# A change to a kernel

A Trainium2 kernel in raw Bass. Each change is traced through the code before it is run; then its result is given, and at the end why.

## The inputs

From the reference program:

~~~python
kernel_name = 'mk_gnn_ffn_d2_gnn_r8_821e35'
~~~

The reference program's inputs, by name, type and shape:

~~~text
x: float32 [6250, 256]
src: int32 [106250]
dst: int32 [106250]
edge_attr_64: float32 [106250, 64]
L0_gnn_W: float32 [256, 256]
L0_gnn_att_src: float32 [4, 64]
L0_gnn_att_dst: float32 [4, 64]
L0_gnn_bias: float32 [256]
L0_ffn_router_w1: float32 [256, 128]
L0_ffn_router_b1: float32 [128]
L0_ffn_router_w2: float32 [128, 6]
L0_ffn_router_b2: float32 [6]
L0_ffn_expert_w1: float32 [6, 256, 256]
L0_ffn_expert_b1: float32 [6, 256]
L0_ffn_expert_w2: float32 [6, 256, 256]
L0_ffn_expert_b2: float32 [6, 256]
L0_ffn_expert_w3: float32 [6, 256, 256]
L0_ffn_expert_b3: float32 [6, 256]
L1_gnn_W1: float32 [256, 320]
L1_gnn_W2: float32 [256, 256]
L1_gnn_att_l: float32 [1, 256]
L1_gnn_att_r: float32 [1, 256]
L1_gnn_bias: float32 [256]
L1_ffn_Wr: float32 [256, 8]
L1_ffn_br: float32 [8]
L1_ffn_W1: float32 [8, 256, 256]
L1_ffn_b1: float32 [8, 256]
L1_ffn_g1: float32 [8, 256]
L1_ffn_be1: float32 [8, 256]
L1_ffn_m1: float32 [8, 256]
L1_ffn_v1: float32 [8, 256]
L1_ffn_W2: float32 [8, 256, 256]
L1_ffn_b2: float32 [8, 256]
L1_ffn_g2: float32 [8, 256]
L1_ffn_be2: float32 [8, 256]
L1_ffn_m2: float32 [8, 256]
L1_ffn_v2: float32 [8, 256]
L1_ffn_Wo: float32 [8, 256, 256]
L1_ffn_bo: float32 [8, 256]
~~~

## The kernel

This version passes the check below. Parts that the changes do not touch are left out, as marked.

~~~python
from contextlib import ExitStack
import numpy as np
import concourse.bass as bass
# ... lines 4 to 9 stand in the diff
P = 128
N = 6250
D = 256
TN = 125
NT = N // TN
E = 106250
EP = 125
EC = E // EP
C = 4
UE = P * C
UNITS = (E + (UE - 1) * NT) // UE
SU = (UNITS + 1) // 2
Q = 2 * C
LOG_UE = 9
EPAD = E + UE
AE = 64
RING = 4
LAG = 3
BODIES = (SU + LAG) // RING
GT = 2
GN = GT * TN
NG = NT // GT
BIG = 1.0e30
# ... lines 33 to 35 left out
HEADS = (4, 1)
SLOPES = (0.2, 0.01)
EXPERTS = (6, 8)
def build(nc, a, out):
    ctx = ExitStack()
    with ctx:
        def sb(name, shape, dt=F32, scope=ctx):
            return scope.enter_context(nc.sbuf_tensor(name, shape, dt))
        sems = {}
        stage = [0]
        def S(name):
            if name not in sems:
                sems[name] = nc.alloc_semaphore(name=f"{name}_{stage[0]}")
            return sems[name]
# ... lines 50 to 54 left out
        def after(eng, name, count):
            if not isinstance(count, int) or count > 0:
                eng.wait_ge(S(name), count)
        def held(eng, name):
            eng.sem_inc(S(name), 1)
        def copy(out_, in_):
# ... lines 61 to 67 stand in the diff
        X = sb("X", [TN, NT, D])
        ident = sb("ident", [P, P])
        iota_n = sb("iota_n", [P, TN])
        nid = sb("nid", [P, NT])
# ... lines 72 to 77 stand in the diff
        aggr = sb("aggr", [TN, 2, 2])
        mv = sb("mv", [TN, NT, 2])
        std = sb("std", [TN, NT])
        rstd = sb("rstd", [TN, NT])
        ad = [sb(f"ad{l}", [TN, NT * HEADS[l]]) for l in (0, 1)]
        mrun = [sb(f"mrun{l}", [TN, NT * HEADS[l]]) for l in (0, 1)]
        ue_bc = sb("ue_bc", [EP, AE])
        with ExitStack() as sc:
            src_t = sb("src_t", [EP, EC], I32, sc)
            dst_t = sb("dst_t", [EP, EC], I32, sc)
# ... lines 88 to 94 stand in the diff
            int_n = sb("int_n", [P, TN], I32, sc)
            int_nid = sb("int_nid", [P, NT], I32, sc)
            int_base = sb("int_base", [P, NT], I32, sc)
            int_u = sb("int_u", [P, 3], I32, sc)
# ... lines 99 to 112 left out
            jf = sb("jf", [P, 3], F32, sc)
# ... lines 114 to 126 left out
            ea_v = a["edge_attr_64"].rearrange("(p c) f -> p c f", p=EP)
            with nc.Block() as block:
                @block.sync
                def _(sp):
                    sp.dma_start(src_t[:, :], a["src"].rearrange("(p c) -> p c", p=EP)).then_inc(S("src_in"), 16)
                    sp.dma_start(dst_t[:, :], a["dst"].rearrange("(p c) -> p c", p=EP)).then_inc(S("dst_in"), 16)
# ... lines 133 to 146 stand in the diff
                    sp.wait_ge(S("pad_out"), 48)
                    sp.wait_ge(S("pack_out"), 32)
                    sp.wait_ge(S("unit_in"), 16)
# ... lines 150 to 152 left out
                def _(pool):
                    nc.gpsimd.memset(ident[:, :], 0.0).then_inc(S("ident_zero"), 1)
                    pool.wait_ge(S("ident_zero"), 1)
                    nc.gpsimd.affine_select(out=ident[:, :], in_=ident[:, :], compare_op=ALU.not_equal, fill=1.0,
                                            base=0, pattern=[[-1, P]], channel_multiplier=1).then_inc(S("ident_set"), 1)
                    nc.gpsimd.iota(int_n[:, :], pattern=[[1, TN]], base=0, channel_multiplier=0)
                    nc.gpsimd.iota(int_nid[:, :], pattern=[[TN, NT]], base=0, channel_multiplier=1)
                    nc.gpsimd.iota(int_base[:, :], pattern=[[TN, NT]], base=0, channel_multiplier=0)
                    nc.gpsimd.iota(int_tile[:, :], pattern=[[1, NT]], base=0, channel_multiplier=0)
                    nc.gpsimd.iota(int_u[:, :], pattern=[[1, 3]], base=0, channel_multiplier=3).then_inc(S("iotas"), 1)
                    nc.gpsimd.memset(ones[:, :], 1.0)
                    nc.gpsimd.memset(zeros[:, :], 0.0)
# ... lines 165 to 171 stand in the diff
                @block.scalar
                def _(act):
                    act.dma_start(w1a[:, :, :], a["L1_gnn_W1"][:, D:D + AE].rearrange("(o p) f -> p o f", p=P)).then_inc(S("ue_in"), 16)
                    act.dma_start(attl[:, :, :], a["L1_gnn_att_l"].rearrange("z (o p) -> p o z", p=P), allow_slow_non_contiguous=True).then_inc(S("ue_in"), 16)
                    act.wait_ge(S("ue_mm"), 1)
                    nc.scalar.copy(ue_bc[:, :], bank[1][0:EP, 0:AE]).then_inc(S("ue_set"), 1)
                    def load_ea(k, slot):
                        act.dma_start(ea_t[:, slot, :, :], ea_v[:, bass.ds(k * EB, EB), :]).then_inc(S(f"ea_in{slot}"), 16)
# ... lines 180 to 186 left out
                def _(pe):
# ... lines 188 to 191 left out
                    for o in range(2):
                        mm = nc.tensor.matmul(bank[1][0:EP, 0:AE], attl_b[:, o, :], w1a[:, o, :], start=(o == 0), stop=(o == 1))
                    mm.then_inc(S("ue_mm"), 1)
                @block.vector
                def _(v):
# ... lines 197 to 199 left out
                    nc.vector.tensor_copy(base[:, :], int_base[:, :]).then_inc(S("consts"), 1)
# ... lines 201 to 203 left out
                    nc.vector.tensor_scalar(bound[:, :], base[:, :], float(TN), None, ALU.add).then_inc(S("bound"), 1)
                    v.wait_ge(S("fills"), 1)
                    v.wait_ge(S("ue_in"), 32)
                    nc.vector.tensor_copy(attl_b[:, :, :], attl[:, :, :].broadcast_to([P, 2, EP])).then_inc(S("attl_b"), 1)
                    v.wait_ge(S("dst_in"), 16)
                    v.wait_ge(S("src_in"), 16)
# ... lines 210 to 216 stand in the diff
                        nc.vector.tensor_scalar(below[:, :], dstf[:, :], bound[0:EP, bass.ds(t, 1)], 0.0, ALU.is_lt, ALU.add,
                                                accum_out=cnt[:, bass.ds(t + 1, 1)]).then_inc(S("bound"), 1)
                    v.wait_ge(S("bound"), NT + 1)
                    v.sem_inc(S("counts"), 1)
                    v.wait_ge(S("ptr_mm"), 1)
                    k = [0]
                    def step(ins):
                        k[0] += 1
                        ins.then_inc(S("unit_step"), 1)
# ... lines 226 to 234 left out
                    step(nc.vector.tensor_tensor(ge[:, :, :], uf[:, :].unsqueeze(2).broadcast_to([P, 3, NT]),
                                                 ends[:, :].unsqueeze(1).broadcast_to([P, 3, NT]), ALU.is_ge))
                    step(nc.vector.tensor_reduce(jf[:, :], ge[:, :, :], AX.X, ALU.add))
                    step(nc.vector.tensor_scalar(jf[:, :], jf[:, :], float(NT - 1), None, ALU.min))
                    step(nc.vector.tensor_tensor(hot[:, :, :], jf[:, :].unsqueeze(2).broadcast_to([P, 3, NT]),
                                                 tile_f[:, :].unsqueeze(1).broadcast_to([P, 3, NT]), ALU.is_equal))
                    step(nc.vector.tensor_tensor(hot[:, :, :], hot[:, :, :], off[:, :].unsqueeze(1).broadcast_to([P, 3, NT]), ALU.mult))
# ... lines 242 to 249 stand in the diff
                        v.wait_ge(S("q_step"), kk * 2) if not isinstance(kk, int) else None
                        nc.vector.tensor_tensor(qp[:, :, :], ea_t[:, slot, :, :], ue_bc[:, :].unsqueeze(1).broadcast_to([EP, EB, AE]),
                                                ALU.mult).then_inc(S("ea_used"), 1)
                        v.wait_ge(S("ea_used"), kk + 1)
                        nc.vector.tensor_reduce(q_t[:, bass.ds(kk * EB, EB)], qp[:, :, :], AX.X, ALU.add).then_inc(S("q_step"), 2)
# ... lines 255 to 259 left out
                    v.sem_inc(S("q_made"), 1)
# ... lines 261 to 286 left out
        def node_rows(l, acc, sc):
            H = HEADS[l]
            DH = D // H
            W = DH + 1
            NW = H * W + H
# ... lines 292 to 303 left out
            with nc.Block() as block:
# ... lines 305 to 325 left out
                def _(pe):
                    if l == 1:
# ... lines 328 to 331 left out
                        for k in range(2):
                            for o in range(2):
                                mm = nc.tensor.matmul(bank[2 + k][:, 0:1], wraw[:, o, k * P:(k + 1) * P], attc[:, o, :],
# ... lines 335 to 337 left out
                    with pe.Fori(0, NT // 2) as h:
                        for r in range(2):
                            t1 = h * 2 + (r + 1)
                            pe.wait_ge(S(p + "xn"), t1)
                            for k in range(2):
                                mm = nc.tensor.transpose(bank[4 + r][:, k * P:k * P + TN], xn[:, r, k * P:(k + 1) * P], ident[0:TN, 0:TN])
                            mm.then_inc(S(p + "xT"), 1)
                            pe.wait_ge(S(p + "xnT"), t1)
                            for k in range(2):
                                mm = nc.tensor.matmul(bank[6 + r][0:TN, 0:NW], xnT[:, r, k, :], wext[:, k, :], start=(k == 0), stop=(k == 1))
# ... lines 348 to 357 left out
                def _(v):
                    if l == 0:
# ... lines 360 to 366 left out
                        for k in range(2):
                            nc.vector.tensor_reduce(wext[:, k, 0:H * W].rearrange("p (h w) -> p h w", h=H)[:, :, DH], pv[:, 0, k, :, :], AX.X, ALU.add)
                            ins = nc.vector.tensor_reduce(wext[:, k, H * W:NW], pv[:, 1, k, :, :], AX.X, ALU.add)
# ... lines 370 to 399 left out
        def attention(l, acc, sc):
            H = HEADS[l]
            DH = D // H
            W = DH + 1
            HW = H * W
# ... lines 405 to 411 stand in the diff
            MT = sb(p + "MT", [TN, 2, 2, C, P], F32, sc)
            dloc = sb(p + "dloc", [P, 2, Q, H], F32, sc)
            b = sb(p + "b", [P, 2, Q, H], F32, sc)
            LT = sb(p + "LT", [Q * H, P], F32, sc)
            NEQ = sb(p + "NEQ", [Q * H, P + 1], F32, sc)
            FB = sb(p + "FB", [Q * H, P], F32, sc)
            RUN = sb(p + "RUN", [Q * H, P], F32, sc)
            SEL = sb(p + "SEL", [Q * H, P], F32, sc)
            RS = sb(p + "RS", [P, 2, Q, H], F32, sc)
            gone = sb(p + "gone", [TN, Q, H], F32, sc)
            top = sb(p + "top", [TN, Q, H], F32, sc)
            amax = sb(p + "amax", [TN, 2, H], F32, sc)
            zn = sb(p + "zn", [TN, 2, H], F32, sc)
            mloc = sb(p + "mloc", [TN, 2, H], F32, sc)
            rhs2 = sb(p + "rhs2", [TN, 2, 2, H], F32, sc)
            delta = sb(p + "delta", [TN, 2, H], F32, sc)
            c1 = sb(p + "c1", [TN, RING, 2, H], F32, sc)
            ze = sb(p + "ze", [P, Q, H], F32, sc)
# ... lines 430 to 480 stand in the diff
                    run(sp, slot)
                @block.gpsimd
                def _(pool):
                    def slot(i, r):
# ... lines 485 to 492 stand in the diff
                                                         bass.IndirectOffsetOnAxis(ap=pack[:, r, q, 0:1], axis=0)).then_inc(S(p + f"rows_in{r}"), 16)
                    run(pool, slot)
                @block.tensor
# ... lines 496 to 596 stand in the diff
                            if l == 0:
                                nc.vector.tensor_copy(b[:, r % 2, :, :], src_part).then_inc(S(p + "b"), 1)
# ... lines 599 to 662 stand in the diff
                                copy(m_at, rhs2[:, u, 1, :]).then_inc(S(p + "mrun"), 1)
# ... lines 664 to 696 stand in the diff
            DH = D // H
            W = DH + 1
            HW = H * W
            p = f"f{l}_"
            bias = sb(p + "bias", [TN, D], F32, sc)
            den = sb(p + "den", [TN, NT * H], F32, sc)
            y = sb(p + "y", [TN, 2, D], F32, sc)
            with nc.Block() as block:
                @block.sync
                def _(sp):
                    sp.dma_start(bias[:, :], a[f"L{l}_gnn_bias"].rearrange("(o d) -> o d", o=1).broadcast_to([TN, D])).then_inc(S(p + "bias"), 16)
                @block.vector
                def _(v):
                    nc.vector.tensor_scalar(den[:, :], acc[:, :].rearrange("p (t w) -> p t w", w=W)[:, :, DH], 1e-30, None, ALU.max).then_inc(S(p + "den"), 1)
# ... lines 711 to 739 left out
        def experts(l, sc):
            NX = EXPERTS[l]
# ... lines 742 to 750 left out
            NQ = (2, 10)[l]
# ... lines 752 to 757 left out
            before = sb(p + "before", [TN, NX, NX], F32, sc)
# ... lines 759 to 776 left out
            def run(eng, slot):
                slot(0, 0)
                slot(1, 1)
                with eng.Fori(0, (NXT - 4) // 2) as it:
                    for r in range(2):
                        slot(it * 2 + (2 + r), r)
                slot(NXT - 2, 0)
                slot(NXT - 1, 1)
# ... lines 785 to 929 left out
                    def slot(i, r):
                        def prep(k):
                            if not isprep(i):
                                return
                            if k == 0:
                                act.wait_ge(S(p + "xT"), i + 1)
                                nc.scalar.copy(xnT[:, r, :, :], bank[6][:, :].rearrange("p (k n) -> p k n", k=2)[:, :, 0:GN]).then_inc(S(p + "xnT"), 1)
                            if k == 2 and l == 0:
                                act.wait_ge(S(p + "rh_mm"), i + 1)
                                nc.scalar.activation(rhT[:, :], bank[7][:, 0:GN], ACT.Relu, bias=br1[:, :]).then_inc(S(p + "rhT"), 1)
                            if k == 3:
                                act.wait_ge(S(p + "gate"), i * NGATE + 3)
                                nc.scalar.activation(ex[:, :, :], lg[:, :, :], ACT.Exp).then_inc(S(p + "ex"), 1)
                                if l == 0:
                                    act.wait_ge(S(p + "gate"), i * NGATE + NGATE)
                                    nc.scalar.activation(ex[:, :, :], lg[:, :, :], ACT.Exp).then_inc(S(p + "ex2"), 1)
                            if k == 5:
                                act.wait_ge(S(p + "cwT_mm"), i + 1)
                                nc.scalar.copy(cwT[:, :, :], bank[7][0:NX, 0:2 * P].rearrange("p (u n) -> p u n", u=GT)[:, :, 0:TN]).then_inc(S(p + "cwT"), 1)
                        def relu(e, q):
                            if not isexp(i):
                                return
                            dst = h1 if q == 0 else h2[:, e % 2, :, :]
                            act.wait_ge(S(p + f"h{q + 1}_mm"), (i - 1) * NX + (e + 1))
                            if q == 0 and (e or not isinstance(i, int) or i >= 2):
                                after(act, p + "h2_mm", (i - 1) * NX + e)
                            if q == 1 and (e >= 2 or not isinstance(i, int) or i >= 2):
                                after(act, p + "o_mm", (i - 1) * NX + (e - 1))
                            for m in range(2):
                                if l == 0:
                                    ins = nc.scalar.activation(dst[:, m, :], bank[2 * q + m][:, 0:GN], ACT.Relu, bias=tab[:, m, q, e:e + 1])
                                else:
                                    ins = nc.scalar.activation(dst[:, m, :], bank[2 * q + m][:, 0:GN], ACT.Relu, bias=bi_c[:, q, m, e:e + 1],
                                                               scale=sc_c[:, q, m, e:e + 1])
                            ins.then_inc(S(p + f"h{q + 1}"), 1)
                        prep(0)
                        for e in range(NX + 1):
                            if e == 0:
                                relu(0, 0)
                            else:
                                relu(e - 1, 1)
                                if e < NX:
                                    relu(e, 0)
                            prep(e + 1)
# ... lines 974 to 1102 left out
~~~

## The check

Each version is built for the chip and then run in the instruction-level simulator with its race detector on. The run must end, and the outputs must be finite and agree with the reference within bounds. A version can fail by a data race, a semaphore race, a deadlock, NaN or inf, wrong values, a read of memory that it has not written, or a refusal by the build. The simulator fills memory that was never written with NaN and refuses most reads of bytes that still belong to an earlier tile.

## Change 1, to the kernel above

~~~diff
--- before.py
+++ after.py
@@ -4,6 +4,7 @@
 from concourse import mybir
 F32 = mybir.dt.float32
 I32 = mybir.dt.int32
+BF16 = mybir.dt.bfloat16
 ALU = mybir.AluOpType
 ACT = mybir.ActivationFunctionType
 AX = mybir.AxisListType
@@ -61,7 +62,8 @@
             return nc.vector.tensor_scalar(out_, in_, 1.0, None, ALU.mult)
         bank = [ctx.enter_context(nc.psum_tensor(f"bank{k}", [P, 512], F32)) for k in range(8)]
         pack_d = nc.dram_tensor("edge_pack", [EPAD, 2], I32).ap()
-        dst_d = nc.dram_tensor("edge_dst", [EPAD], F32).ap()
+        dst_d = nc.dram_tensor("edge_dst", [2, EPAD], BF16).ap()
+        ubase_d = nc.dram_tensor("unit_base", [3 * P], F32).ap()
         q_d = nc.dram_tensor("edge_q", [EPAD], F32).ap()
         unit_d = nc.dram_tensor("unit_table", [3 * P, 2], I32).ap()
         rows_d = [nc.dram_tensor(f"rows{l}", [N, HEADS[l] * (D // HEADS[l] + 1)], F32).ap() for l in (0, 1)]
@@ -72,6 +74,9 @@
         base = sb("base", [P, NT])
         ones = sb("ones", [P, P])
         unit_i = sb("unit_i", [1, 6 * P], I32)
+        ubase = sb("ubase", [P, 3 * P])
+        unode = sb("unode", [P, 3 * P])
+        ones_bf = sb("ones_bf", [2, TN], BF16)
         eps_ln = sb("eps_ln", [P, 1])
         eps_bn = sb("eps_bn", [P, 1])
         stats = sb("stats", [TN, 2, 6])
@@ -88,7 +93,10 @@
             dstf = sb("dstf", [EP, EC], F32, sc)
             pack_t = sb("pack_t", [EP, EC, 2], I32, sc)
             pad_pack = sb("pad_pack", [P, C, 2], I32, sc)
-            pad_f = sb("pad_f", [P, C], F32, sc)
+            pad_hl = sb("pad_hl", [P, 2, C], BF16, sc)
+            lo_i = sb("lo_i", [EP, EC], I32, sc)
+            hl = sb("hl", [EP, 2, EC], BF16, sc)
+            ub = sb("ub", [P, 3], F32, sc)
             pad_q = sb("pad_q", [P, C], F32, sc)
             below = sb("below", [EP, EC], F32, sc)
             cnt = sb("cnt", [EP, NT + 1], F32, sc)
@@ -133,14 +141,16 @@
                     sp.dma_start(X[:, :, :], a["x"].rearrange("(t p) d -> p t d", p=TN)).then_inc(S("x_in"), 16)
                     sp.wait_ge(S("pads_set"), 1)
                     sp.dma_start(pack_d[E:EPAD, :].rearrange("(p c) k -> p c k", p=P), pad_pack[:, :, :]).then_inc(S("pad_out"), 16)
-                    sp.dma_start(dst_d[E:EPAD].rearrange("(p c) -> p c", p=P), pad_f[:, :]).then_inc(S("pad_out"), 16)
+                    sp.dma_start(dst_d[:, E:EPAD].rearrange("k (p c) -> p k c", p=P), pad_hl[:, :, :]).then_inc(S("pad_out"), 16)
                     sp.dma_start(q_d[E:EPAD].rearrange("(p c) -> p c", p=P), pad_q[:, :]).then_inc(S("pad_out"), 16)
                     sp.wait_ge(S("pack_made"), 1)
                     sp.dma_start(pack_d[0:E, :].rearrange("(p c) k -> p c k", p=EP), pack_t[:, :, :]).then_inc(S("pack_out"), 16)
-                    sp.dma_start(dst_d[0:E].rearrange("(p c) -> p c", p=EP), dstf[:, :]).then_inc(S("pack_out"), 16)
+                    sp.dma_start(dst_d[:, 0:E].rearrange("k (p c) -> p k c", p=EP), hl[:, :, :]).then_inc(S("pack_out"), 16)
                     sp.wait_ge(S("units_made"), 1)
                     sp.dma_start(unit_d.rearrange("(p k) t -> p k t", p=P), unit_t[:, :, :]).then_inc(S("unit_out"), 16)
-                    sp.wait_ge(S("unit_out"), 16)
+                    sp.dma_start(ubase_d.rearrange("(p k) -> p k", p=P), ub[:, :]).then_inc(S("unit_out"), 16)
+                    sp.wait_ge(S("unit_out"), 32)
+                    sp.dma_start(ubase[:, :], ubase_d.rearrange("(o u) -> o u", o=1).broadcast_to([P, 3 * P])).then_inc(S("ubase_in"), 16)
                     sp.dma_start(unit_i[:, :], unit_d.rearrange("(o u) t -> o (u t)", o=1)).then_inc(S("unit_in"), 16)
                     sp.wait_ge(S("q_made"), 1)
                     sp.dma_start(q_d[0:E].rearrange("(p c) -> p c", p=EP), q_t[:, :]).then_inc(S("q_out"), 16)
@@ -165,7 +175,9 @@
                     nc.gpsimd.memset(eps_ln[:, :], LN_EPS)
                     nc.gpsimd.memset(eps_bn[:, :], BN_EPS)
                     nc.gpsimd.memset(cnt[:, :], 0.0).then_inc(S("fills"), 1)
-                    nc.gpsimd.memset(pad_f[:, :], -1.0)
+                    nc.gpsimd.memset(pad_hl[:, 0, :], -1.0)
+                    nc.gpsimd.memset(pad_hl[:, 1, :], 0.0)
+                    nc.gpsimd.memset(ones_bf[:, :], 1.0)
                     nc.gpsimd.memset(pad_q[:, :], 0.0)
                     nc.gpsimd.memset(pad_pack[:, :, 0:1], 0)
                     nc.gpsimd.memset(pad_pack[:, :, 1:2].bitcast(F32), -1.0).then_inc(S("pads_set"), 1)
@@ -210,7 +222,11 @@
                     nc.vector.tensor_copy(dstf[:, :], dst_t[:, :]).then_inc(S("dstf"), 1)
                     nc.vector.tensor_copy(pack_t[:, :, 0], src_t[:, :])
                     v.wait_ge(S("dstf"), 1)
-                    nc.vector.tensor_copy(pack_t[:, :, 1].bitcast(F32), dstf[:, :]).then_inc(S("pack_made"), 1)
+                    nc.vector.tensor_copy(pack_t[:, :, 1].bitcast(F32), dstf[:, :])
+                    nc.vector.tensor_scalar(lo_i[:, :], dst_t[:, :], P - 1, None, ALU.bitwise_and).then_inc(S("lo"), 1)
+                    v.wait_ge(S("lo"), 1)
+                    nc.vector.tensor_copy(hl[:, 1, :], lo_i[:, :])
+                    nc.vector.tensor_tensor(hl[:, 0, :], dst_t[:, :], lo_i[:, :], ALU.subtract).then_inc(S("pack_made"), 1)
                     v.wait_ge(S("bound"), 1)
                     with v.Fori(0, NT) as t:
                         v.wait_ge(S("bound"), t + 1)
@@ -242,8 +258,11 @@
                     step(nc.vector.tensor_reduce(sf[:, :], hot[:, :, :], AX.X, ALU.add))
                     step(nc.vector.scalar_tensor_tensor(sf2[:, :], uf[:, :], float(UE), sf[:, :], ALU.mult, ALU.add))
                     step(nc.vector.tensor_scalar(sf2[:, :], sf2[:, :], float(E), None, ALU.min))
+                    nc.vector.tensor_scalar(ub[:, :], jf[:, :], float(TN), None, ALU.mult)
                     nc.vector.tensor_copy(unit_t[:, :, 0], sf2[:, :])
                     nc.vector.tensor_copy(unit_t[:, :, 1], jf[:, :]).then_inc(S("units_made"), 1)
+                    v.wait_ge(S("ubase_in"), 16)
+                    nc.vector.tensor_scalar(unode[:, :], ubase[:, :], nid[:, 0:1], -1.0, ALU.add, ALU.mult)
                     v.wait_ge(S("ue_set"), 1)
                     def edge_scores(kk, slot, n):
                         v.wait_ge(S(f"ea_in{slot}"), n)
@@ -405,7 +424,7 @@
             slope = SLOPES[l]
             p = f"g{l}_"
             pack = sb(p + "pack", [P, RING, Q, 2], I32, sc)
-            drow = sb(p + "drow", [P, 2, 2, UE], F32, sc)
+            drow = sb(p + "drow", [2, 2, 2, UE], BF16, sc)
             qe = sb(p + "qe", [P, RING, Q], F32, sc)
             G = sb(p + "G", [P, RING, Q, HW], F32, sc)
             M = sb(p + "M", [P, RING, Q, TN], F32, sc)
@@ -430,51 +449,55 @@
             le = sb(p + "le", [P, Q, H], F32, sc)
             te = sb(p + "te", [P, Q, H], F32, sc)
             tm = sb(p + "tm", [P, 2, Q, H], F32, sc)
+            wt = sb(p + "wt", [P, 2, Q, H], F32, sc)
             QH = Q * H
             adl, mr = ad[l], mrun[l]
-            def slots(slot):
+            rowT_ps = bank[0][0:QH, 0:2 * P]
+            V_ps = bank[6][0:TN, 0:2 * QH]
+            selT_ps = bank[1][:, 0:2 * QH]
+            Xe_ps = bank[7][:, 0:2 * QH]
+            def run(eng, slot):
                 for i in range(RING):
                     slot(i, i)
-                yield
-                for i in range(SU + LAG - RING, SU + LAG):
-                    slot(i, i % RING)
-                yield
-            def run(eng, slot):
-                peeled = slots(slot)
-                next(peeled)
                 with eng.Fori(0, BODIES - 2) as it:
                     for r in range(RING):
                         slot(it * RING + (RING + r), r)
-                next(peeled)
+                for i in range(SU + LAG - RING, SU + LAG):
+                    slot(i, i % RING)
             def has(i, lag):
                 return not isinstance(i, int) or lag <= i < SU + lag
+            def late(i, k):
+                return not isinstance(i, int) or i >= k
             def filled(i, r, n):
                 if isinstance(i, int):
                     return (i // RING + 1) * n
                 return (i - r) * (n // RING) + n
+            def filled2(i, r, n):
+                if isinstance(i, int):
+                    return (i // 2 + 1) * n
+                return (i - r % 2) * (n // 2) + n
             with nc.Block() as block:
                 @block.sync
                 def _(sp):
                     def slot(i, r):
                         if not has(i, 0):
                             return
-                        if not isinstance(i, int) or i >= RING:
+                        if late(i, RING):
                             after(sp, p + f"rows_in{r}", filled(i - RING, r, 16 * Q))
                             held(sp, p + "rows_seen")
                             after(sp, p + "dloc", i - (RING - 1))
                             held(sp, p + "dloc_seen")
-                        if not isinstance(i, int) or i >= 2:
-                            after(sp, p + "MT", i - 1)
-                            held(sp, p + "MT_seen")
-                        if l == 1 and (not isinstance(i, int) or i >= RING):
+                        if late(i, 2):
+                            after(sp, p + "spread", i - 1)
+                            held(sp, p + "spread_seen")
+                        if l == 1 and late(i, RING):
                             after(sp, p + "b", i - (RING - 1))
                         held(sp, p + "slot_seen")
                         for u in range(2):
                             s = sp.value_load(unit_i[0:1, bass.ds(i * 4 + 2 * u, 1)], min_val=0, max_val=E)
                             sp.dma_start(pack[:, r, u * C:(u + 1) * C, :],
                                          pack_d[bass.ds(s, UE), :].rearrange("(p c) k -> p c k", p=P)).then_inc(S(p + f"pack_in{r}"), 16)
-                            sp.dma_start(drow[:, r % 2, u, :],
-                                         dst_d[bass.ds(s, UE)].rearrange("(o e) -> o e", o=1).broadcast_to([P, UE])).then_inc(S(p + f"drow_in{r}"), 16)
+                            sp.dma_start(drow[:, r % 2, u, :], dst_d[:, bass.ds(s, UE)]).then_inc(S(p + f"drow_in{r % 2}"), 16)
                             if l == 1:
                                 sp.dma_start(qe[:, r, u * C:(u + 1) * C],
                                              q_d[bass.ds(s, UE)].rearrange("(p c) -> p c", p=P)).then_inc(S(p + f"q_in{r}"), 16)
@@ -485,8 +508,8 @@
                         if not has(i, 0):
                             return
                         pool.wait_ge(S(p + f"pack_in{r}"), filled(i, r, 32))
-                        if not isinstance(i, int) or i >= RING:
-                            after(pool, p + "summed", i - (RING - 1))
+                        if late(i, RING):
+                            after(pool, p + "summed", i * 2 - 2 * (RING - 1))
                         held(pool, p + "pool_seen")
                         for q in range(Q):
                             nc.gpsimd.indirect_dma_start(G[:, r, q, :], None, rows_d[l],
@@ -496,101 +519,204 @@
                 def _(pe):
                     def slot(i, r):
                         r1, r2 = (r - 1) % RING, (r - 2) % RING
+                        if has(i, 0):
+                            pe.wait_ge(S(p + f"drow_in{r % 2}"), filled2(i, r, 32))
+                            if late(i, 1):
+                                after(pe, p + "mt_abs", i)
+                            for u in range(2):
+                                mm = nc.tensor.matmul(bank[2 + u][0:TN, :], ones_bf[:, :], drow[:, r % 2, u, :], start=True, stop=True)
+                            mm.then_inc(S(p + "spread"), 1)
                         if has(i, 1):
                             pe.wait_ge(S(p + "SEL"), i)
                             held(pe, p + "sel_seen")
-                            nc.tensor.transpose(bank[1][:, 0:QH], SEL[:, :], ident[0:QH, 0:QH])
-                            nc.tensor.transpose(bank[1][:, QH:2 * QH], NEQ[:, 1:P + 1], ident[0:QH, 0:QH]).then_inc(S(p + "selT"), 1)
+                            nc.tensor.transpose(selT_ps[:, 0:QH], SEL[:, :], ident[0:QH, 0:QH])
+                            nc.tensor.transpose(selT_ps[:, QH:2 * QH], NEQ[:, 1:P + 1], ident[0:QH, 0:QH]).then_inc(S(p + "selT"), 1)
+                            pe.wait_ge(S(p + "RS"), i)
+                            if late(i, 2):
+                                after(pe, p + "top", i - 1)
+                            for q in range(Q):
+                                mm = nc.tensor.matmul(V_ps[:, q * 2 * H:(q + 1) * 2 * H], M[:, r1, q, :], RS[:, :, q, :], start=True, stop=True)
+                            mm.then_inc(S(p + "V"), 1)
+                        def sums(u):
+                            if not has(i, 2):
+                                return
+                            pe.wait_ge(S(p + "scaled"), i * 2 - (3 - u))
+                            if late(i, 3):
+                                after(pe, p + "acc", i * 2 - (5 - u))
+                            for q in range(u * C, (u + 1) * C):
+                                mm = nc.tensor.matmul(bank[4 + u][0:TN, 0:HW], M[:, r2, q, :], G[:, r2, q, :],
+                                                      start=(q % C == 0), stop=(q % C == C - 1))
+                            mm.then_inc(S(p + "summed"), 1)
+                        sums(0)
                         if has(i, 0):
                             pe.wait_ge(S(p + "b"), i + 1)
-                            nc.tensor.transpose(bank[0][0:QH, 0:P], b[:, r % 2, :, :].rearrange("p q h -> p (q h)"), ident[:, :])
-                            nc.tensor.transpose(bank[0][0:QH, P:2 * P], dloc[:, r % 2, :, :].rearrange("p q h -> p (q h)"), ident[:, :]).then_inc(S(p + "rowT"), 1)
+                            if late(i, 1):
+                                after(pe, p + "RUN", i)
+                            held(pe, p + "b_seen")
+                            nc.tensor.transpose(rowT_ps[:, 0:P], b[:, r % 2, :, :].rearrange("p q h -> p (q h)"), ident[:, :])
+                            nc.tensor.transpose(rowT_ps[:, P:2 * P], dloc[:, r % 2, :, :].rearrange("p q h -> p (q h)"), ident[:, :]).then_inc(S(p + "rowT"), 1)
                         if has(i, 1):
-                            pe.wait_ge(S(p + "RS"), i)
-                            for q in range(Q):
-                                mm = nc.tensor.matmul(bank[2][0:TN, q * 2 * H:(q + 1) * 2 * H], M[:, r1, q, :], RS[:, :, q, :], start=True, stop=True)
-                            mm.then_inc(S(p + "V"), 1)
                             pe.wait_ge(S(p + "rhs2"), i)
-                            if not isinstance(i, int) or i >= 2:
+                            pe.wait_ge(S(p + "MT"), i)
+                            if late(i, 2):
                                 after(pe, p + "te", i - 1)
                             for q in range(Q):
-                                mm = nc.tensor.matmul(bank[3][:, q * 2 * H:(q + 1) * 2 * H], MT[:, r1 % 2, q // C, q % C, :],
+                                mm = nc.tensor.matmul(Xe_ps[:, q * 2 * H:(q + 1) * 2 * H], MT[:, r1 % 2, q // C, q % C, :],
                                                       rhs2[:, q // C, :, :], start=True, stop=True)
                             mm.then_inc(S(p + "Xe"), 1)
-                        if has(i, 2):
-                            pe.wait_ge(S(p + "scaled"), i - 1)
-                            if not isinstance(i, int) or i >= 4:
-                                after(pe, p + "merged", i - 3)
-                            for q in range(Q):
-                                mm = nc.tensor.matmul(bank[4 + 2 * (r2 % 2) + q // C][0:TN, 0:HW], M[:, r2, q, :], G[:, r2, q, :],
-                                                      start=(q % C == 0), stop=(q % C == C - 1))
-                            mm.then_inc(S(p + "summed"), 1)
+                        sums(1)
                     run(pe, slot)
                 @block.scalar
                 def _(act):
                     def slot(i, r):
-                        r1 = (r - 1) % RING
+                        r1, r2 = (r - 1) % RING, (r - 2) % RING
                         if has(i, 1):
                             act.wait_ge(S(p + "selT"), i)
-                            if not isinstance(i, int) or i >= 2:
+                            if late(i, 2):
                                 after(act, p + "V", i - 1)
-                            nc.scalar.copy(RS[:, :, :, :].rearrange("p k q h -> p (k q h)"), bank[1][:, 0:2 * QH]).then_inc(S(p + "RS"), 1)
+                            nc.scalar.copy(RS[:, :, :, :].rearrange("p k q h -> p (k q h)"), selT_ps).then_inc(S(p + "RS"), 1)
+                        if has(i, 2):
+                            act.wait_ge(S(p + "tm"), i - 1)
+                            to = wt[:, r % 2, :, :] if l == 1 else G[:, r2, :, :].rearrange("p q (h w) -> p q h w", h=H)[:, :, :, DH]
+                            nc.scalar.activation(to, tm[:, r % 2, :, :], ACT.Exp).then_inc(S(p + "w"), 1)
                         if has(i, 0):
-                            act.wait_ge(S(p + "rowT"), i + 1)
-                            if not isinstance(i, int) or i >= 1:
-                                after(act, p + "NEQ", i)
-                            nc.scalar.copy(LT[:, :], bank[0][0:QH, P:2 * P]).then_inc(S(p + "LT"), 1)
+                            act.wait_ge(S(p + "spread"), i + 1)
+                            if late(i, 2):
+                                after(act, p + "Xe", i - 1)
+                            for u in range(2):
+                                ins = nc.scalar.activation(MT[:, r % 2, u, :, :], bank[2 + u][0:TN, :].rearrange("p (e c) -> p c e", c=C), ACT.Abs,
+                                                           bias=unode[0:TN, bass.ds(i * 2 + u, 1)])
+                            ins.then_inc(S(p + "mt_abs"), 1)
                         if has(i, 1):
                             act.wait_ge(S(p + "delta"), i)
-                            if not isinstance(i, int) or i >= RING:
+                            if late(i, RING):
                                 after(act, p + "merged", i - (RING - 1))
                             nc.scalar.activation(c1[:, r1, :, :], delta[:, :, :], ACT.Exp).then_inc(S(p + "c1"), 1)
-                            act.wait_ge(S(p + "tm"), i)
-                            nc.scalar.activation(G[:, r1, :, :].rearrange("p q (h w) -> p q h w", h=H)[:, :, :, DH], tm[:, r1 % 2, :, :],
-                                                 ACT.Exp).then_inc(S(p + "w"), 1)
+                        if has(i, 0):
+                            act.wait_ge(S(p + "mt_abs"), i + 1)
+                            nc.scalar.activation(MT[:, r % 2, :, :, :], MT[:, r % 2, :, :, :], ACT.Relu, bias=ones[0:TN, 0:1], scale=-1.0).then_inc(S(p + "MT"), 1)
+                            act.wait_ge(S(p + "rowT"), i + 1)
+                            if late(i, 1):
+                                after(act, p + "NEQ", i)
+                            nc.scalar.copy(LT[:, :], rowT_ps[:, P:2 * P]).then_inc(S(p + "LT"), 1)
                     run(act, slot)
                 @block.vector
                 def _(v):
                     nc.vector.memset(NEQ[:, :], 1.0).then_inc(S(p + "NEQ_set"), 1)
                     v.wait_ge(S(p + "NEQ_set"), 1)
+                    V = V_ps.rearrange("p (q k h) -> p q k h", k=2, h=H)
+                    XE = Xe_ps.rearrange("p (q k h) -> p q k h", k=2, h=H)
                     def tile_of(i, u):
                         return v.value_load(unit_i[0:1, bass.ds(i * 4 + (2 * u + 1), 1)], min_val=0, max_val=NT - 1)
                     def slot(i, r):
                         r1, r2, r3 = (r - 1) % RING, (r - 2) % RING, (r - 3) % RING
-                        one, cur, two, three = has(i, 1), has(i, 0), has(i, 2), has(i, 3)
-                        jc = [tile_of(i, u) for u in range(2)] if cur else None
+                        cur, one, two, three = (has(i, k) for k in range(4))
+                        jm = [tile_of(i - 3, u) for u in range(2)] if three else None
+                        jn = [tile_of(i - 1, u) for u in range(2)] if one else None
+                        def merge(u):
+                            if not three:
+                                return
+                            if u == 0:
+                                v.wait_ge(S(p + "summed"), i * 2 - 4)
+                                v.wait_ge(S(p + "c1"), i - 2)
+                            if u == 1 or late(i, 4):
+                                after(v, p + "acc", (i - 3) * 2 + u)
+                            for h in range(H):
+                                at = acc[:, bass.ds(jm[u] * HW + h * W, W)]
+                                ins = nc.vector.scalar_tensor_tensor(at, at, c1[:, r3, u, h:h + 1], bank[4 + u][0:TN, h * W:(h + 1) * W],
+                                                                     ALU.mult, ALU.add)
+                            ins.then_inc(S(p + "acc"), 1)
+                        def scale(k):
+                            if not two:
+                                return
+                            if k == 0:
+                                v.wait_ge(S(p + "w"), i - 1)
+                            if l == 0:
+                                g = G[:, r2, 2 * k:2 * k + 2, :].rearrange("p q (h w) -> p (q h) w", h=H)
+                                ins = nc.vector.tensor_tensor(g[:, :, 0:DH], g[:, :, 0:DH], g[:, :, DH:W].broadcast_to([P, 2 * H, DH]), ALU.mult)
+                            else:
+                                if k == 0:
+                                    nc.vector.memset(G[:, r2, :, DH:W], 1.0)
+                                m = M[:, r2, 2 * k:2 * k + 2, :]
+                                ins = nc.vector.tensor_tensor(m, m, wt[:, r % 2, 2 * k:2 * k + 2, :].broadcast_to([P, 2, TN]), ALU.mult)
+                            if k % 2 == 1:
+                                ins.then_inc(S(p + "scaled"), 1)
+                        def incidence(k):
+                            if not cur:
+                                return
+                            if k == 0:
+                                v.wait_ge(S(p + "dloc"), i + 1)
+                            ins = nc.vector.tensor_tensor(M[:, r, 2 * k:2 * k + 2, :], iota_n[:, :].unsqueeze(1).broadcast_to([P, 2, TN]),
+                                                          dloc[:, r % 2, 2 * k:2 * k + 2, 0:1].broadcast_to([P, 2, TN]), ALU.is_equal)
+                            if k == 3:
+                                ins.then_inc(S(p + "M"), 1)
                         if one:
                             v.wait_ge(S(p + "LT"), i)
-                            if not isinstance(i, int) or i >= 2:
+                            if late(i, 2):
                                 after(v, p + "selT", i - 1)
                             nc.vector.tensor_tensor(NEQ[:, 1:P], LT[:, 1:P], LT[:, 0:P - 1], ALU.not_equal).then_inc(S(p + "NEQ"), 1)
                         if cur:
                             v.wait_ge(S(p + f"pack_in{r}"), filled(i, r, 32))
-                            if not isinstance(i, int) or i >= 2:
+                            if late(i, 2):
                                 after(v, p + "rowT", i - 1)
                             for u in range(2):
                                 ins = nc.vector.tensor_scalar(dloc[:, r % 2, u * C:(u + 1) * C, :],
                                                               pack[:, r, u * C:(u + 1) * C, 1:2].bitcast(F32).broadcast_to([P, C, H]),
-                                                              base[:, bass.ds(jc[u], 1)], None, ALU.subtract)
+                                                              ubase[:, bass.ds(i * 2 + u, 1)], None, ALU.subtract)
                             ins.then_inc(S(p + "dloc"), 1)
                         if one:
                             v.wait_ge(S(p + "NEQ"), i)
                             nc.vector.tensor_scalar(FB[:, :], NEQ[:, 0:P], -BIG, None, ALU.mult).then_inc(S(p + "FB"), 1)
-                        if cur:
-                            v.wait_ge(S(p + f"drow_in{r}"), filled(i, r, 32))
-                            if not isinstance(i, int) or i >= 2:
-                                after(v, p + "Xe", i - 1)
-                            nc.vector.tensor_scalar(MT[:, r % 2, 0, :, :], drow[0:TN, r % 2, 0, :].rearrange("p (e c) -> p c e", c=C),
-                                                    nid[0:TN, bass.ds(jc[0], 1)], None, ALU.is_equal)
+                        incidence(0)
                         if one:
                             v.wait_ge(S(p + "FB"), i)
-                            nc.vector.tensor_tensor_scan(RUN[:, :], FB[:, :], bank[0][0:QH, 0:P], 0.0, ALU.add, ALU.max).then_inc(S(p + "RUN"), 1)
-                        if cur:
-                            nc.vector.tensor_scalar(MT[:, r % 2, 1, :, :], drow[0:TN, r % 2, 1, :].rearrange("p (e c) -> p c e", c=C),
-                                                    nid[0:TN, bass.ds(jc[1], 1)], None, ALU.is_equal).then_inc(S(p + "MT"), 1)
+                            nc.vector.tensor_tensor_scan(RUN[:, :], FB[:, :], rowT_ps[:, 0:P], 0.0, ALU.add, ALU.max).then_inc(S(p + "RUN"), 1)
+                        if two:
+                            v.wait_ge(S(p + "Xe"), i - 1)
+                            nc.vector.tensor_tensor(ze[:, :, :], b[:, r % 2, :, :], XE[:, :, 0, :], ALU.add).then_inc(S(p + "ze"), 1)
                         if one:
                             v.wait_ge(S(p + "RUN"), i)
                             nc.vector.tensor_tensor(SEL[:, :], RUN[:, :], NEQ[:, 1:P + 1], ALU.mult).then_inc(S(p + "SEL"), 1)
+                        if two:
+                            v.wait_ge(S(p + "ze"), i - 1)
+                            nc.vector.scalar_tensor_tensor(le[:, :, :], ze[:, :, :], slope, ze[:, :, :], ALU.mult, ALU.max).then_inc(S(p + "le"), 1)
+                        if one:
+                            for u in range(2):
+                                copy(rhs2[:, u, 0, :], adl[:, bass.ds(jn[u] * H, H)])
+                        if two:
+                            v.wait_ge(S(p + "le"), i - 1)
+                            nc.vector.tensor_tensor(te[:, :, :], le[:, :, :], XE[:, :, 1, :], ALU.subtract).then_inc(S(p + "te"), 1)
+                        incidence(1)
+                        if two:
+                            v.wait_ge(S(p + "te"), i - 1)
+                            if late(i, 4):
+                                after(v, p + "w", i - 3)
+                            nc.vector.tensor_scalar(tm[:, r % 2, :, :], te[:, :, :], 0.0, None, ALU.min).then_inc(S(p + "tm"), 1)
+                        merge(0)
+                        incidence(2)
+                        merge(1)
+                        if one:
+                            v.wait_ge(S(p + "V"), i)
+                            nc.vector.tensor_scalar(gone[:, :, :], V[:, :, 1, :], -1.0, BIG, ALU.add, ALU.mult).then_inc(S(p + "gone"), 1)
+                        scale(0)
+                        if one:
+                            v.wait_ge(S(p + "gone"), i)
+                            nc.vector.tensor_tensor(top[:, :, :], gone[:, :, :], V[:, :, 0, :], ALU.add).then_inc(S(p + "top"), 1)
+                        scale(1)
+                        if one:
+                            v.wait_ge(S(p + "top"), i)
+                            nc.vector.tensor_reduce(amax[:, :, :], top[:, :, :].rearrange("p (u c) h -> p u h c", u=2), AX.X, ALU.max).then_inc(S(p + "amax"), 1)
+                        scale(2)
+                        if one:
+                            v.wait_ge(S(p + "amax"), i)
+                            nc.vector.tensor_tensor(zn[:, :, :], amax[:, :, :], rhs2[:, :, 0, :], ALU.add).then_inc(S(p + "zn"), 1)
+                        scale(3)
+                        if three:
+                            v.wait_ge(S(p + "acc"), (i - 3) * 2 + 2)
+                            v.sem_inc(S(p + "merged"), 1)
+                        if one:
+                            v.wait_ge(S(p + "zn"), i)
+                            nc.vector.scalar_tensor_tensor(mloc[:, :, :], zn[:, :, :], slope, zn[:, :, :], ALU.mult, ALU.max).then_inc(S(p + "mloc"), 1)
                         if cur:
                             v.wait_ge(S(p + f"rows_in{r}"), filled(i, r, 16 * Q))
                             src_part = G[:, r, :, :].rearrange("p q (h w) -> p q h w", h=H)[:, :, :, DH]
@@ -599,64 +725,17 @@
                             else:
                                 v.wait_ge(S(p + f"q_in{r}"), filled(i, r, 32))
                                 nc.vector.tensor_tensor(b[:, r % 2, :, :], src_part, qe[:, r, :].unsqueeze(2), ALU.add).then_inc(S(p + "b"), 1)
-                            v.wait_ge(S(p + "dloc"), i + 1)
-                            nc.vector.tensor_tensor(M[:, r, :, :], iota_n[:, :].unsqueeze(1).broadcast_to([P, Q, TN]),
-                                                    dloc[:, r % 2, :, 0:1].broadcast_to([P, Q, TN]), ALU.is_equal).then_inc(S(p + "M"), 1)
-                        jm = [tile_of(i - 3, u) for u in range(2)] if three else None
-                        def merge(u):
-                            if not three:
-                                return
-                            at = acc[:, bass.ds(jm[u] * HW, HW)]
-                            if u == 0:
-                                v.wait_ge(S(p + "summed"), i - 2)
-                                v.wait_ge(S(p + "c1"), i - 2)
-                            if u == 1 or not isinstance(i, int) or i >= 4:
-                                after(v, p + "acc", (i - 3) * 2 + u)
-                            a3 = at.rearrange("p (h w) -> p h w", h=H)
-                            nc.vector.tensor_tensor(a3, a3, c1[:, r3, u, :].unsqueeze(2).broadcast_to([TN, H, W]), ALU.mult).then_inc(S(p + "acc_c"), 1)
-                            return at
-                        def add(u, at):
-                            if not three:
-                                return
-                            v.wait_ge(S(p + "acc_c"), (i - 3) * 2 + (u + 1))
-                            ins = nc.vector.tensor_tensor(at, at, bank[4 + 2 * (r3 % 2) + u][0:TN, 0:HW], ALU.add)
-                            ins.then_inc(S(p + "acc"), 1)
                         if one:
-                            jn = [tile_of(i - 1, u) for u in range(2)]
-                            V = bank[2][0:TN, 0:2 * QH].rearrange("p (q k h) -> p q k h", k=2, h=H)
-                            if not isinstance(i, int) or i >= 2:
-                                after(v, p + "Xe", i - 1)
-                            for u in range(2):
-                                copy(rhs2[:, u, 0, :], adl[:, bass.ds(jn[u] * H, H)])
-                        at0 = merge(0)
-                        if one:
-                            v.wait_ge(S(p + "V"), i)
-                            nc.vector.tensor_scalar(gone[:, :, :], V[:, :, 1, :], -1.0, BIG, ALU.add, ALU.mult).then_inc(S(p + "gone"), 1)
-                        add(0, at0)
-                        if one:
-                            v.wait_ge(S(p + "gone"), i)
-                            nc.vector.tensor_tensor(top[:, :, :], gone[:, :, :], V[:, :, 0, :], ALU.add).then_inc(S(p + "top"), 1)
-                        at1 = merge(1)
-                        if one:
-                            v.wait_ge(S(p + "top"), i)
-                            nc.vector.tensor_reduce(amax[:, :, :], top[:, :, :].rearrange("p (u c) h -> p u h c", u=2), AX.X, ALU.max).then_inc(S(p + "amax"), 1)
-                        add(1, at1)
-                        if three:
-                            v.wait_ge(S(p + "acc"), (i - 3) * 2 + 2)
-                            v.sem_inc(S(p + "merged"), 1)
-                        if one:
-                            v.wait_ge(S(p + "amax"), i)
-                            nc.vector.tensor_tensor(zn[:, :, :], amax[:, :, :], rhs2[:, :, 0, :], ALU.add).then_inc(S(p + "zn"), 1)
-                            v.wait_ge(S(p + "zn"), i)
-                            nc.vector.scalar_tensor_tensor(mloc[:, :, :], zn[:, :, :], slope, zn[:, :, :], ALU.mult, ALU.max).then_inc(S(p + "mloc"), 1)
                             v.wait_ge(S(p + "mloc"), i)
-                            if not isinstance(i, int) or i >= 2:
+                            if late(i, 2):
                                 after(v, p + "c1", i - 1)
                             for u in range(2):
                                 m_at = mr[:, bass.ds(jn[u] * H, H)]
-                                if u == 1 or not isinstance(i, int) or i >= 2:
+                                if u == 1 or late(i, 2):
                                     after(v, p + "mrun", (i - 1) * 2 + u)
                                 nc.vector.tensor_tensor(rhs2[:, u, 1, :], mloc[:, u, :], m_at, ALU.max).then_inc(S(p + "mnew"), 1)
+                                if u == 0:
+                                    incidence(3)
                                 v.wait_ge(S(p + "mnew"), (i - 1) * 2 + (u + 1))
                                 nc.vector.tensor_tensor(delta[:, u, :], m_at, rhs2[:, u, 1, :], ALU.subtract).then_inc(S(p + "delta_u"), 1)
                                 v.wait_ge(S(p + "delta_u"), (i - 1) * 2 + (u + 1))
@@ -664,33 +743,8 @@
                             v.wait_ge(S(p + "mrun"), (i - 1) * 2 + 2)
                             v.sem_inc(S(p + "rhs2"), 1)
                             v.sem_inc(S(p + "delta"), 1)
-                        def scale(k):
-                            if not two:
-                                return
-                            if k == 0:
-                                v.wait_ge(S(p + "w"), i - 1)
-                            g = G[:, r2, 2 * k:2 * k + 2, :].rearrange("p q (h w) -> p (q h) w", h=H)
-                            ins = nc.vector.tensor_tensor(g[:, :, 0:DH], g[:, :, 0:DH], g[:, :, DH:W].broadcast_to([P, 2 * H, DH]), ALU.mult)
-                            if k == 3:
-                                ins.then_inc(S(p + "scaled"), 1)
-                        scale(0)
-                        scale(1)
-                        XE = bank[3][:, 0:2 * QH].rearrange("p (q k h) -> p q k h", k=2, h=H)
-                        if one:
-                            v.wait_ge(S(p + "Xe"), i)
-                            nc.vector.tensor_tensor(ze[:, :, :], b[:, r1 % 2, :, :], XE[:, :, 0, :], ALU.add).then_inc(S(p + "ze"), 1)
-                        scale(2)
-                        if one:
-                            v.wait_ge(S(p + "ze"), i)
-                            nc.vector.scalar_tensor_tensor(le[:, :, :], ze[:, :, :], slope, ze[:, :, :], ALU.mult, ALU.max).then_inc(S(p + "le"), 1)
-                        scale(3)
-                        if one:
-                            v.wait_ge(S(p + "le"), i)
-                            nc.vector.tensor_tensor(te[:, :, :], le[:, :, :], XE[:, :, 1, :], ALU.subtract).then_inc(S(p + "te"), 1)
-                            v.wait_ge(S(p + "te"), i)
-                            if not isinstance(i, int) or i >= 3:
-                                after(v, p + "w", i - 2)
-                            nc.vector.tensor_scalar(tm[:, r1 % 2, :, :], te[:, :, :], 0.0, None, ALU.min).then_inc(S(p + "tm"), 1)
+                        else:
+                            incidence(3)
                     run(v, slot)
         def finish_attention(l, acc, sc):
             H = HEADS[l]
~~~

### Trace

1. The diff, hunk by hunk.
 - Constants: a `BF16` name.
 - DRAM: `dst_d` becomes `[2, EPAD]` bf16; `ubase_d` is new.
 - SBUF, kept: `ubase`, `unode` `[P, 384]`, `ones_bf` `[2, 125]`. SBUF, setup: `pad_hl`, `lo_i`, `hl`, `ub`.
 - Setup SP: `dst_d` stores from `hl`/`pad_hl`, an `ubase` round trip, `unit_out` wait 32, `ubase_in`.
 - Setup Pool: fills for `pad_hl`, `ones_bf`.
 - Setup DVE: `lo_i`, `hl`, `ub`, `unode`; semaphore `lo`.
 - Attention buffers: `drow` `[2,2,2,512]` bf16, `wt`; bank views.
 - SP: `drow_in{r % 2}`, `spread`. Pool: `summed` counts two per slot.
 - PE: spread into banks 2, 3; V in bank 6, Xe in bank 7, sums in banks 4, 5.
 - ACT: `MT` by Abs, then Relu. DVE: a new order, merges by one op, weighting of M for l = 1.

2. Setup values. `lo_i = dst & 127`, then `v.wait_ge(S("lo"), 1)`, then `hl[:, 1]` takes lo and `hl[:, 0]` takes dst − lo with `pack_made`. Lo is at most 127 and hi at most 48·128 = 6144, both exact in bf16. The int32 subtract in fp32 is exact below 2^24. The AND acts on raw bits with the integer immediate 127. `pack_made` sits on the last DVE write, so `pack_t` and `hl` precede both stores. Pads are −1 + 0. The shapes `[125,2,850]` and `[128,2,4]` match the rearranged `dst_d`, innermost contiguous.

3. Is `ubase` ready and correctly ordered? `ub = jf*TN`, unit 3p+k, and `ubase_d` is viewed `(p k)`, so entry u belongs to unit u. `ub` is issued before the `units_made` increment; SP waits `unit_out` 32 for both stores before reading either table. DVE waits `ubase_in` 16 before `unode = -(ubase + nid[:,0])`, with `nid[p,0] = p`. SP's next blocking wait, `q_made`, comes after the `ubase` DMA is issued, so no cycle forms. `unode` precedes later DVE work in this block and is used only in later blocks; `node_rows` opens its own Block in between. The end-of-block code is not printed.

4. Loop bounds. UNITS = 131800 // 512 = 257, SU = 129, SU+LAG = 132, BODIES = 33. `run` covers 0–3, 4–127, 128–131. The largest unit column is 2·128+1 = 257 < 384. `s` at most E gives E+512 = EPAD.

5. Can one `drow_in` wait be met by another slot's bytes? SP at i waits `spread` ≥ i−1; PE raises it once per slot, so the matmul of slot i−2 is complete, after its own full `drow_in` wait. `filled2` gives 32, 32, 64, 64 for i = 0..3; for i = 6, r = 2 it is 6·16+32 = 128 = (3+1)·32. Only one slot per parity is in flight, and the same wait closes the overwrite of `drow`.

6. Spread and MT. `ones_bf` `[2,125]` times `drow` `[2,512]` writes 512 fp32, one bank per u, and yields hi+lo on every row. ACT waits `spread` ≥ i+1 and computes |dst − node|, then waits `mt_abs` ≥ i+1 and takes Relu(1 − x): exactly 1 or 0 for integers. `(e c) -> c e` fits the `(p c)` edge order of `pack`. PE rewrites banks 2/3 after `mt_abs` ≥ i, the last read. MT of slot i−2 is read by Xe in PE slot i−1, count i−1, and ACT waits `Xe` ≥ i−1. PE waits `MT` ≥ i for edge slot i−1. Closed.

7. Bank 0 has two readers. ACT reads `LT`; DVE reads RUN in slot i+1 after `LT`, so they do not overlap. PE slot i waits `RUN` ≥ i, which covers both reads of slot i−1. Bank 1: PE's V waited `RS` ≥ i before the next slot's selT. Bank 6: `top` ≥ i−1 is the last read of the previous V. Bank 7: `te` ≥ i−1 is DVE slot i's last read of the previous Xe, and `le`, `ze` come before it.

8. Sums. Scaled counts after DVE slot i are 2i−3 at k = 1 and 2i−2 at k = 3; PE asks for `i * 2 - (3 - u)`, the same. At i = 2: 1 and 2. `acc` after merge(u) of slot i is 2i−5+u; PE asks for `i * 2 - (5 - u)`, so bank 4+u has been read before it is rewritten. Merge waits `summed` ≥ 2i−4, both sums of PE slot i−1, edge slot i−3, matching r3. At i = 3 that is 2; at 131 it is 258, reached in PE slot 130.

9. May `incidence(0)` in slot i overwrite `M[:, r]` before edge slot i−4 is consumed? No wait for the readers of the old M stands beside it. But merge in DVE slot i−1 waited `summed` ≥ 2(i−1)−4 = 2i−6, which is PE slot i−2, edges i−4. For i = 4, slot 3 waited 2. Closed by the earlier merge. Pool's `G` reuse waits the same 2i−6.

10. M read by V before it is complete? `incidence(3)` of slot i−1 precedes SEL of slot i in DVE program order; V waits RS, selT, SEL ≥ i. The Trainium skill describes the VectorE queue as strict FIFO, with the next op starting only when the pipe is drained. The intervening waits on `NEQ`, `FB`, `RUN` are completions of later DVE ops. At i = 0 the `else` issues `incidence(3)`; for i ≥ 1 it is in the u = 0 branch.

11. For l = 1, M is scaled in place. Its V read (PE slot i−1, count i−1) was awaited by `gone` in DVE slot i−1. `wt[:, r%2]` is written by ACT after `tm` ≥ i−1, read after `w` ≥ i−1; its older value was read in DVE slot i−2, before this `tm`. The memset of column DH to 1 follows the `b` read of slot i−2 and makes the denominator sum. For l = 0, `w` goes into G as the weight column and scales the other columns.

12. Other reuse. `dloc` and `b`: `rowT` ≥ i−1 covers PE's reads in slot i−2; `ze` reads the old `b` earlier in the same slot. `rhs2`: `ze`'s wait `Xe` ≥ i−1 comes before the copies. `RS`: `V` ≥ i−1. `tm`: `w` ≥ i−3 is ACT slot i−2. `c1`: `merged` ≥ i−3 covers edge slot i−5. `delta`: `c1` ≥ i−1.

13. Deadlock, middle trip i. DVE `gone` needs V, hence RS, hence selT, hence SEL, earlier in DVE's slot. PE's first wait `mt_abs` ≥ i is ACT slot i−1. ACT's first wait, selT ≥ i, needs PE slot i−1's sums(1), fed by DVE slot i−1 scale(3). DVE `scale(0)` needs ACT's `w`, which follows RS and `tm`, earlier. PE rowT needs `b`, needing `rows_in`, from Pool's `summed` 2i−6. Xe needs `rhs2` ≥ i at DVE's end; of Xe and `c1`, the DVE waits met before it ask for no more than Xe ≥ i−1 and `c1` ≥ i−1. ACT Relu and LT(i) come after `delta` ≥ i and are first required by PE Xe(i) and DVE slot i+1. Tail slots drop the `cur` parts on every engine alike. No cycle.

14. Operand legality. The merge's `scalar_tensor_tensor` has one PSUM tensor, one SBUF tensor and a `[125,1]` scalar, W at most 257. Its slices per head are disjoint, and merge(1) waits merge(0)'s `acc`. ACT reads PSUM freely; GpSimd touches none. Per partition `drow` drops 8192 to 4096 bytes while the kept tables add about 3.3 KiB, so attention barely changes. Setup grows by about 10 KiB; its total cannot be formed, as lines are left out.

15. Weighing. No access is left unordered, and values agree with the old one-hot forms. The riskiest new access is M rewritten in pieces at slot i, closed by `v.wait_ge(S(p + "summed"), i * 2 - 4)` one slot earlier. Remaining doubts are builder acceptance of the integer AND and the dynamic ACT bias, and hidden setup space. The forecast is a pass.

Verdict before the run: it passes the check (chance of passing: 83 in 100).

### Result

The version passed the check.

## Why change 1 passed

A near version failed with a data race:

~~~text
PsumBankConflict: PSUM bank conflict (core 0): DVE READ(bank1) and the earlier PE WRITE(bank1) both use PSUM bank 1, partitions 0-31, and nothing orders them: the earlier instruction is PE instruction #233 and engine DVE is only synchronized with PE instructions through #229.
Prior Instruction I-1344 :  PE Matmult out=[dt.float32@bank1_set+32:[[512, 128], [1, 32]]] in=[dt.float32@ident_set:[[128, 32], [1, 32]], dt.float32@g0_NEQ_set+1:[[129, 32], [1, 128]]] start_tensor_calc=True stop_tensor_calc=True is_transpose=True tile_size=(32, 128) tile_position=(0, 0)  update:S[g0_selT_3]++1
[cut]
~~~

From that version to this one:

~~~diff
--- before.py
+++ after.py
@@ -454,7 +454,7 @@
             adl, mr = ad[l], mrun[l]
             rowT_ps = bank[0][0:QH, 0:2 * P]
-            V_ps = bank[0][0:TN, 2 * P:2 * P + 2 * QH]
+            V_ps = bank[6][0:TN, 0:2 * QH]
             selT_ps = bank[1][:, 0:2 * QH]
-            Xe_ps = bank[1][:, 2 * P:2 * P + 2 * QH]
+            Xe_ps = bank[7][:, 0:2 * QH]
             def run(eng, slot):
                 for i in range(RING):
@@ -542,8 +542,8 @@
                                 return
                             pe.wait_ge(S(p + "scaled"), i * 2 - (3 - u))
-                            if u == 0 and late(i, 4):
-                                after(pe, p + "merged", i - 3)
+                            if late(i, 3):
+                                after(pe, p + "acc", i * 2 - (5 - u))
                             for q in range(u * C, (u + 1) * C):
-                                mm = nc.tensor.matmul(bank[4 + 2 * (r2 % 2) + u][0:TN, 0:HW], M[:, r2, q, :], G[:, r2, q, :],
+                                mm = nc.tensor.matmul(bank[4 + u][0:TN, 0:HW], M[:, r2, q, :], G[:, r2, q, :],
                                                       start=(q % C == 0), stop=(q % C == C - 1))
                             mm.then_inc(S(p + "summed"), 1)
@@ -624,5 +624,5 @@
                             for h in range(H):
                                 at = acc[:, bass.ds(jm[u] * HW + h * W, W)]
-                                ins = nc.vector.scalar_tensor_tensor(at, at, c1[:, r3, u, h:h + 1], bank[4 + 2 * (r3 % 2) + u][0:TN, h * W:(h + 1) * W],
+                                ins = nc.vector.scalar_tensor_tensor(at, at, c1[:, r3, u, h:h + 1], bank[4 + u][0:TN, h * W:(h + 1) * W],
                                                                      ALU.mult, ALU.add)
                             ins.then_inc(S(p + "acc"), 1)
~~~

The tight spot is where PE refills a PSUM bank that another engine still reads. `selT_ps` is in bank 1. Its transposes wait only for `SEL` ≥ i, and DVE raises that before `te` reads `XE[:, :, 1, :]` in the same slot.

In this version `Xe_ps = bank[7][:, 0:2 * QH]` keeps that read out of bank 1. PE refills bank 7 only after `te` ≥ i−1, which is that read.

Hunk 1 of the near diff had `Xe_ps` in `bank[1]`. The message gives a DVE read of bank 1 against PE #233, the `g0_NEQ` transpose that raises `g0_selT`. The DVE read is `te`: `ze` and `te` are the only DVE reads of `Xe_ps`, and `ze` is issued before the SEL that PE #233 waits for. Separate column ranges did not help: the message names the bank and partitions 0-31, and the PSUM page of the Trainium skill guards by bank × quadrant.

Banks 6 and 7 came free because hunks 2 and 3 put the sums in `bank[4 + u]` alone. `acc` ≥ 2i−5+u lets PE refill one only after its last merge. In the attention stage before the change, Xe already had `bank[3]` to itself. A chip run was not run; the page gives such a collision as an error.

The trace in hindsight. The forecast was right. Step 7 decided it: it found the last reader of banks 0, 1, 6 and 7, and step 8 did so for banks 4 and 5 with `acc` at 2i−5+u.

Step 10 is false in "with the next op starting only when the pipe is drained": the VectorE page says a next op that is not held starts earlier, and that the drain is not a data-visibility fence. Its FIFO order and the later DVE completions remain.

Step 13 is inexact in two places, without harm to its result. PE's first wait in a slot is `drow_in`, and `mt_abs` is the second. The Relu of ACT slot i is needed by the Xe of edge slot i, which PE issues in slot i+1, since `MT` ≥ i in PE slot i is ACT slot i−1.

Recounted true: 257 units, 132 slots, `summed` 258, 8192 to 4096 bytes.

The pass settles the build doubts of step 15: the integer AND, the dynamic bias and the setup space. Steps 3 and 14 leaned on left-out lines.

To carry over. When two PSUM results are packed into one bank, or a bank's second buffer is dropped, find the last read of every tenant of that bank and check that the next PE write into it waits for that read, whatever columns it uses.
